# A change to a kernel

A Trainium2 kernel in raw Bass. Each change is traced through the code before it is run; then its result is given, and at the end why.

## The inputs

From the reference program:

~~~python
kernel_name = 'mk_gnn_resnorm_d2_gnn_r32_619fd0'
~~~

The reference program's inputs, by name, type and shape:

~~~text
x: float32 [3125, 128]
src: int32 [100000]
dst: int32 [100000]
edge_weight: float32 [100000]
L0_gnn_Wm: float32 [257, 128]
L0_gnn_bm: float32 [128]
L0_gnn_W1: float32 [256, 128]
L0_gnn_b1: float32 [128]
L0_gnn_W2: float32 [128, 128]
L0_gnn_b2: float32 [128]
L1_gnn_W1l: float32 [256, 128]
L1_gnn_b1l: float32 [256]
L1_gnn_W1r: float32 [256, 128]
L1_gnn_W2l: float32 [128, 256]
L1_gnn_b2l: float32 [128]
L1_gnn_W2r: float32 [128, 256]
~~~

## The kernel

This version passes the check below. Parts that the changes do not touch are left out, as marked.

~~~python
import concourse.bass as bass
from concourse import mybir
from contextlib import ExitStack
P = 128
N = 3125
F = 128
HID2 = 256
E = 100000
NT = -(-N // P)
LASTN = N - (NT - 1) * P
SB = 256
NS = -(-E // SB)
# ... lines 13 to 19 left out
AW = N + W
AWORDS = NT * AW // 2
HR = 4
GR = 4
# ... lines 24 to 37 left out
STEP = -(-P // ROWS)
OWN = tuple(range(STEP + 6, NG - 2, STEP))
MERGED = 22 * P
ORDER = (0, 1, 2, 3, 4, 5, 6)
PAIRS = [(t, min(2, NT - t)) for j in ORDER for t in range(4 * j, min(4 * j + 4, NT), 2)]
PAIR_STARTS = [t for t, m in PAIRS]
SOURCES = [h for t, m in PAIRS for h in range(t, t + m)]
CHUNKS = ((0, 4), (4, 8), (8, 12), (12, 16), (16, 20), (20, 23), (23, NT))
MOST = 18
CR = 8
WIDE = 8
PICKS = ((17, 7), (28, 17), (37, 28), (48, 37), (60, 50), (80, 71), (93, 85))
PICKED = tuple(g for g, _ in PICKS)
CENTER = 1562
SPLITS = ((3, 0, 8), (4, 8, 16), (5, 16, 24), (5, 24, NT))
HOTS = 4
ROW = AW // 2
SPARE = 801
NODES = "a source node, which is below N"
STARTS = "a superbatch's first destination node, which is below N"
def size(t):
    return LASTN if t == NT - 1 else P
def last_group(t):
    return min(NG - 1, 8 * t + 9)
def turn(t):
    return NG if t == NT - 1 else last_group(t)
def span(j):
    return (512 * j, 512 * j + 512) if j < 5 else (2560, MERGED) if j == 5 else (MERGED, N)
def columns(j):
    return CHUNKS[j][0] * P, min(CHUNKS[j][1] * P, N)
def parts_of(j):
    t0, t1 = CHUNKS[j]
    whole = min(t1, NT - 1) - t0
    return [(t0, whole, P)] + ([(NT - 1, 1, LASTN)] if t1 == NT else [])
def plan():
    made = []
    for p in range(4):
        s = 32 * p + 38
        for q in range(p):
            made.append((s, p, 4 * q, 4 * q + 4, True))
            s += 2
        s = max(s, 32 * p + 49)
        for j in range(p + 1):
            made.append((s, j, 4 * p, 4 * p + 4, j == 0))
            s += 2
    for j in range(4):
        made.append((162 + j, j, 16, 18, j == 0))
    for q in range(4):
        made.append((166 + 2 * q, 4, 4 * q, 4 * q + 4, True))
    for j in range(4):
        made.append((177 + j, j, 18, 20, j == 0))
    made.append((181, 4, 16, 20, True))
    for n, q in enumerate((4, 0, 1, 2, 3)):
        made.append((183 + n, 5, 4 * q, 4 * q + 4, n > 0))
    for j in range(6):
        made.append((190 + j, j, 20, LATE, j == 0))
# ... lines 94 to 100 stand in the diff
def landings(g):
    return sum(0 if i in PICKED else 4 - (i in OWN) for i in range(g % GR, g + 1, GR))
def hots(k):
    return [(i, h) for i, (g, a) in enumerate(PICKS) if a <= k < g
            for h in range(NT * (k - a) // (g - a), NT * (k - a + 1) // (g - a))]
def picked_before(k):
    return max([g for g in PICKED if g < k], default=-1)
def supers(g):
    return range(2 * g, min(2 * g + 2, NS))
def edges(g):
    return len(supers(g)) * SB
def gnn_kernel(nc, x, src, dst, w, Wm, bm, W1, b1, W2, b2, W1lT, b1l, W1rT, W2lT, b2l, W2rT, out):
    f32, i32, bf16, f16, f32r = mybir.dt.float32, mybir.dt.int32, mybir.dt.bfloat16, mybir.dt.float16, mybir.dt.float32r
    ALU, ACT = mybir.AluOpType, mybir.ActivationFunctionType
    def dram(name, shape, dt=f32):
        return nc.dram_tensor(name, shape, dt, kind="Internal").ap()
    zs_d = dram("zs_d", [NT * P, F])
    x1_d = dram("x1_d", [NT * P, F])
    r_d = dram("r_d", [NT * P, F])
    g_d = dram("g_d", [NT * P, F])
    parts_d = dram("parts_d", [NT * P, 3 * F], bf16)
    zr_d = dram("zr_d", [2 * P, NT * P])
    scale_d = dram("scale_d", [1, NT * P])
    mask_d = dram("mask_d", [1, EW + SB], bf16)
    wp_d = dram("wp_d", [9, EW], bf16)
    ww_d = dram("ww_d", [3, F], bf16)
    run_d = dram("run_d", [EW, F])
    ctx = ExitStack()
    with ctx:
        def sb(name, shape, dt=f32):
            return ctx.enter_context(nc.sbuf_tensor(name, shape, dt))
        def sem(name):
            return ctx.enter_context(nc.semaphore(name))
        def carve(base, *shapes):
            at, views = 0, []
            for dt, *dims in shapes:
                words = 1
                for d in dims:
                    words *= d
                words = -(-words // 2) if dt in (bf16, f16) else words
                v = base[:, at:at + words]
                v = v if dt == f32 else v.bitcast(dt)
                n = 1
                for d in dims:
                    n *= d
                v = v[:, 0:n]
                if len(dims) == 2:
                    v = v.rearrange("p (a b) -> p a b", b=dims[1])
                if len(dims) == 3:
                    v = v.rearrange("p (a b c) -> p a b c", b=dims[1], c=dims[2])
                if len(dims) == 4:
                    v = v.rearrange("p (a b c d) -> p a b c d", b=dims[1], c=dims[2], d=dims[3])
                at += words
                views.append(v)
            assert at <= base.shape[1], (at, base.shape)
            return views
        ident = sb("ident", [P, P])
        ones_b = sb("ones_b", [P, P], bf16)
        first_n = sb("first_n", [P, 8], i32)
        eps = sb("eps", [P, 1])
        large = sb("large", [P, 1], i32)
        cols = sb("cols", [P, 5])
        b2_c = sb("b2_c", [P, F])
        ww9 = sb("ww9", [P, F], bf16)
        w1a, w1b, wc, w2 = (sb(n, [P, F]) for n in ("w1a", "w1b", "wc", "w2"))
        w1r = sb("w1r", [P, HID2])
        st = sb("st", [P, 2, 6])
        mv = sb("mv", [P, 2, 2])
        sd = sb("sd", [P, 2])
        rs = sb("rs", [P, 2])
        bm_c, b1_c, c0_c, b1l_c = cols[:, 0:1], cols[:, 1:2], cols[:, 2:3], cols[:, 3:5]
        node_c = sb("node_c", [P, NT])
        adj_at = -(-nc.sbuf_base // 32) * 32
        adj_w = sb("adj_w", [P, AWORDS])
        adj = adj_w[:, :].bitcast(bf16).rearrange("p (h n) -> p h n", n=AW)
        (xin, xT, zs_s, dst_i, src_i, w_s, dst_f, src_f, hi_i, hi_f, lo_f, rel, key_f, ends_f, key3_f, key2_f, res,
         wp_s, mask_s, io_i, num_i, num_f, dn_i, dn_f, bad, over, wd, wdT, ww_row, ww_res, ww_p, none_s, count_e, all_i) = carve(
            adj_w,
            (f32, NT, F), (f32, NT * P), (f32, NT, F),
            (i32, BB, SB), (i32, BB, SB), (f32, BB, SB), (f32, BB, SB), (f32, BB, SB), (i32, BB, SB), (f32, BB, SB),
            (f32, BB, SB), (f32, BB, SB), (f32, BB, SB), (f32, BB, SB), (f32, BB, SB), (f32, BB, P), (f32, BB, SB),
            (bf16, 3, BB, SB), (bf16, BB, SB),
            (i32, 512), (i32, BB), (f32, BB), (i32, BB), (f32, BB), (f32, 6, BB), (f32, 5), (f32, F), (f32, F),
            (f32, F), (f32, F), (bf16, 3, F), (bf16, 2), (f32, BB), (i32, NT))
        high_at, low_at = ROW - 2 * F, ROW - F
        zs_raw = adj_w.rearrange("p (h n) -> p h n", n=ROW)[:, :, low_at:ROW]
        zs_r = [nc.alloc_sbuf_tensor_at(f"zs_r{n}", [P, (h1 - h0) * ROW], f32r, offset=adj_at + 4 * h0 * ROW)[:, :]
                .rearrange("p (h n) -> p h n", n=ROW) for n, (_, h0, h1) in enumerate(SPLITS)]
        zs_high = [z[:, :, high_at:low_at] for z in zs_r]
        zs_low = [z[:, :, low_at:ROW] for z in zs_r]
        def spare(row, n, lead=0):
            return slice(row * ROW + SPARE + lead, row * ROW + SPARE + lead + n)
        key_i = adj_w[:, spare(0, 512)].bitcast(i32)
        key_w = adj_w[:, spare(1, 512)]
        keys = [adj_w[:, spare(2, 256, 256 * i)].bitcast(f16) for i in range(2)]
        hot_b = [adj_w[:, spare(3 + i // 2, 256, 256 * (i % 2))].bitcast(bf16) for i in range(HOTS)]
        hot_r = [nc.alloc_sbuf_tensor_at(f"hot_r{i}", [P, 512], f32r, offset=adj_at + 32 * ((ROW * (5 + i) + SPARE) // 8))[:, :]
                 for i in range(HOTS)]
        AREA = 15776
        area_at = -(-nc.sbuf_base // 32) * 32
        area = sb("area", [P, AREA])
        (aggT, xr0, xTt, _, tmp, hT, pt, zr, xr1, edge,
         src_n, lo_n, key_n, key3_n, key2_n, gring, hot_l, hot_d, hot_x, S, St, mask, sel, i_key, i_hi, i_rel, quad, raw_w) = carve(
            area,
            (f32, AW), (f32, F), (f32, P), (bf16, P), (f32, P), (f32, P), (bf16, 3, F), (f32, 2, P), (f32, P), (bf16, WR, 512),
            (i32, 2, NS), (f32, 2, NS), (f32, 2, NS), (bf16, 2, 2 * NG), (bf16, NS + 1),
            (f32, GR * 4, F),
            (bf16, HR, 2, P), (bf16, HR, 2, COLS), (bf16, HR, NT + 1),
            (f32, 2, 512), (f32, 512), (bf16, MR, 512), (f32, 2, 2, 2, W),
            (f16, COLS + 1), (bf16, NT + 1), (bf16, W + 1), (bf16, 4, 3 * F), (f32, 1024))
        raw_l = raw_w.rearrange("p (a b) -> p a b", b=512)
        quads = quad, raw_w[:, 0:6 * F].bitcast(bf16).rearrange("p (a b) -> p a b", b=3 * F)
        own = raw_w[:, 6 * F:8 * F].rearrange("p (a f) -> p a f", f=F)
        ws = quad.rearrange("p a b -> p (a b)").bitcast(f32)[:, 0:F]
        def raw(g):
            return aggT[:, 512 * g:512 * g + 512] if g < 3 else raw_l[:, g - 3, :]
# ... lines 217 to 228 stand in the diff
            (bf16, NT, 3 * F), (bf16, NT - 20, 3 * F), (f32, 2, 512), (f32, 2, 2, 512), (f32, HID2), (f32, 512),
            (f32, 512), (f32, 2, 2, F))
        G_AT = AW + 5 * F + 512 + 2 * HID2
        RING_AT = G_AT + NT * 3 * F // 2
        def rounded(name, shape, at):
            return nc.alloc_sbuf_tensor_at(name, shape, f32r, offset=-(-(area_at + 4 * at) // 32) * 32)
        g_most = rounded("g_most", [P, MOST, 2, F], G_AT)
        g_few = rounded("g_few", [P, NT - MOST, 2, F], 0)
        counts = rounded("counts", [P, CR, 512], RING_AT)
        def g_of(h):
            n = SOURCES.index(h)
            return g_most[:, n] if n < MOST else g_few[:, n - MOST]
        def g_pair(n):
            t, m = PAIRS[n]
            at = SOURCES.index(t)
            return g_most[0:size(t), at:at + m] if at < MOST else g_few[0:size(t), at - MOST:at - MOST + m]
        w2lr, scT = (w2_0, w2_1), (sc_0, sc_1)
        def x1g(n):
            return (x1_0, x1_1)[n % 4 // 2][:, n % 2]
        def part(h):
            return gparts[:, h, :] if h < 20 else late[:, h - 20, :]
        def x_rows(t):
            return (xr0, xr1)[t % 2]
        zr_last = gparts[:, 20:22, :].rearrange("p a b -> p (a b)").bitcast(f32)[:, 0:HID2].rearrange("p (a b) -> p a b", b=P)
        def zr_of(t):
            return zr_last if t == NT - 1 else zr
        hT_last = gparts[:, NT - 2, :].bitcast(f32)[:, 0:F]
        def hid(t):
            return hT_last if t == NT - 1 else hT
        (_, ev0, yv0, st2, mv2, sd2, rs2) = carve(
            area, (f32, (NT - MOST) * 2 * F + 8), (f32, 512), (f32, 4, F), (f32, 2, 4, 6), (f32, 2, 4, 2), (f32, 2, 4), (f32, 2, 4))
        (_, yv1, ev1) = carve(area, (f32, G_AT - 2 * HID2 - 512), (f32, 4, F), (f32, 512))
        ev, yv = (ev0, ev1), (yv0, yv1)
        def rx(j):
            return (x1_0, x1_1)[j % 2].rearrange("p a b f -> p (a b) f")
        (q_idx, q_mask, q_wp, q_on, q_rows, q_S, q_carry, q_out, node_i, node, q_dst_i, q_dst, q_junk, q_acc, q_cnt, q_has, q_scl,
         q_end, q_e, q_x, q_xT, q_a, q_aT, q_h, q_y, q_o, q_r, q_wd, q_w1l, q_w2l, q_w2r, q_bm, q_b2l, q_one) = carve(
            adj_w,
            (i32, 2), (bf16, SB), (bf16, SB), (f32, SB), (f32, 2, F), (f32, SB), (f32, 1), (f32, 2, P), (i32, NT), (f32, NT),
            (i32, SB), (f32, SB), (f32, 2 * NT, SB), (f32, 2, NT), (f32, 2, NT), (f32, NT), (f32, NT),
            (i32, NT), (f32, F), (f32, F), (f32, P), (f32, F), (f32, P), (f32, 2, P), (f32, F), (f32, F), (f32, F),
            (f32, F), (f32, HID2), (f32, 2, F), (f32, 2, F), (f32, F), (f32, F), (f32, P))
        bank = [ctx.enter_context(nc.psum_tensor(f"bank{i}", [P, 512], f32)) for i in range(8)]
        T_BANK, S_BANK, L_BANK, A_BANK, M0, M1 = bank[0:2], bank[2], bank[3], bank[4:6], bank[6], bank[7]
        clean, consts, order = sem("clean"), sem("consts"), sem("order")
        l_x = [sem(f"l_x{i}") for i in range(4)]
        l_src, l_dst, l_w, l_next, l_starts, l_ws, l_par, l_ww = (
            sem(n) for n in ("l_src", "l_dst", "l_w", "l_next", "l_starts", "l_ws", "l_par", "l_ww"))
        l_first = sem("l_first")
        src_f_ready, src_T, src_ready = sem("src_f_ready"), sem("src_T"), sem("src_ready")
        dst_f_ready, rows_ready = sem("dst_f_ready"), [sem(f"row_ready{i}") for i in range(4)]
        nat_T, nat_sb = sem("nat_T"), sem("nat_sb")
        w_high, w_rest, w_mid, w_ready0, w_ready = (sem(n) for n in ("w_high", "w_rest", "w_mid", "w_ready0", "w_ready"))
        ww_ready, ww_stored = sem("ww_ready"), sem("ww_stored")
        x_T, x_sb, zs_ps, zs_sb, zs_st = sem("x_T"), sem("x_sb"), sem("zs_ps"), sem("zs_sb"), sem("zs_st")
# ... lines 284 to 298 left out
        deg_ps, deg_sb, scale_sb, scale_st = (sem(n) for n in ("deg_ps", "deg_sb", "scale_sb", "scale_st"))
# ... lines 300 to 359 left out
        def _(sp):
# ... lines 361 to 373 left out
                sp.wait_ge(zs_sb, j + 1)
                if size(t) == P:
                    sp.dma_start(tiled(zs_d, t, m), zs_s[:, t:t + m, :]).then_inc(zs_st, 16)
                else:
                    sp.dma_start(zs_d[t * P:N, :], zs_s[0:LASTN, t, :]).then_inc(zs_st, 16)
            def store_weights(c, stored):
                n = BLAST if c == BB - 1 else P
                for j in range(3):
                    sp.dma_start(wp_d[3 * j:3 * j + 3, c * P * SB:(c * P + n) * SB].rearrange("i (q e) -> q i e", e=SB),
                                 wp_s[0:n, :, c, :]).then_inc(stored, 16)
            sp.wait_ge(mask_ready, 1)
            sp.dma_start(mask_d[0:1, 0:1], none_s[0:1, 0:1]).then_inc(mask_st, 16)
            for c in range(BB):
                n = BLAST if c == BB - 1 else P
                sp.dma_start(mask_d[0, 1 + c * P * SB:1 + (c * P + n) * SB].rearrange("(q e) -> q e", e=SB),
                             mask_s[0:n, c, :]).then_inc(mask_st, 16)
            store_rows(0)
            store_rows(1)
            sp.wait_ge(ww_ready, 1)
            sp.dma_start(ww_d.rearrange("a f -> (a f)").rearrange("(o n) -> o n", o=1),
                         ww_p[0:1, :, :].rearrange("p a f -> p (a f)")).then_inc(ww_stored, 16)
            store_rows(2)
            store_rows(3)
            sp.wait_ge(w_ready0, 1)
            store_weights(0, wp_st0)
            store_rows(4)
            sp.wait_ge(ww_stored, 16)
            for j in range(3):
                sp.dma_start(ww9[3 * j:3 * j + 3, :], ww_d[j:j + 1, :].broadcast_to([3, F])).then_inc(l_ww, 16)
            store_rows(5)
            store_rows(6)
            def load_edges(g):
                n, i = edges(g), g % MR
                if g >= MR:
                    sp.wait_ge(scanned, g - MR + 1)
                sp.dma_start(mask[:, i, 0:n], mask_d[0:1, 512 * g:512 * g + n].broadcast_to([P, n])).then_inc(l_mask[i], 16)
                if g >= WR:
                    sp.wait_ge(t_ps, g - WR + 1)
                sp.dma_start(wp9[:, g % WR, 0:n], wp_d[:, 512 * g:512 * g + n]).then_inc(l_wp[g % WR], 16)
            sp.wait_ge(mask_st, 16 * (BB + 1))
            sp.wait_ge(wp_st0, 48)
            load_edges(0)
            load_edges(1)
            sp.wait_ge(w_ready, 1)
            for c in range(1, BB):
                store_weights(c, wp_st)
            def usual():
                def load_quad(n, stored):
                    _, _, h0, h1, _ = PIECES[LOADS[n]]
                    if n >= 2:
                        sp.wait_ge(piece_ps, LOADS[n - 1])
                    sp.wait_ge(x1_st, 32 * stored)
                    sp.dma_start(quads[n % 2][:, 0:h1 - h0, :], tiled(parts_d, h0, h1 - h0)).then_inc(l_quad[n % 2], 16)
                def load_tile(t):
                    if t >= 2:
                        sp.wait_ge(y_sb, t - 1)
# ... lines 430 to 436 stand in the diff
                    sp.dma_start(x1_d[t * P:t * P + k, :], hid(t)[0:k, :]).then_inc(x1_st, 16)
                    if t < NT - 2:
                        sp.wait_ge(parts_sb, t + 1)
                        sp.dma_start(parts_d[t * P:t * P + k, :], pt[0:k, :, :].rearrange("p a f -> p (a f)")).then_inc(x1_st, 16)
                def store_zr(t):
                    k = size(t)
                    sp.wait_ge(zr_sb, t + 1)
                    sp.dma_start(zr_d.rearrange("(a p) n -> p a n", p=P)[:, :, t * P:t * P + k], zr_of(t)[:, :, 0:k]).then_inc(zr_st, 16)
                nodes = []
                def own_rows(k):
                    for i, g in enumerate(OWN):
                        at = (4 * g + 3) * P
                        if k == g - STEP - 2:
                            if i >= 2:
                                sp.wait_ge(t_ps, OWN[i - 2] + 1)
                            sp.dma_start(own_r[:, i % 2, 0:P], src[at:at + P].rearrange("(o e) -> o e", o=1)).then_inc(l_own_r, 16)
                        for r in range(max(0, (k - g + STEP) * ROWS), min(P, (k - g + STEP + 1) * ROWS)):
                            if r == 0:
                                sp.wait_ge(l_own_r, 16 * (i + 1))
                            if r % LOAD == 0:
                                nodes[:] = nc.values_load_multi_w_load_instructions(
                                    own_r[:, i % 2, r:r + LOAD], engines=[mybir.EngineType.SP], min_val=0, max_val=N - 1,
                                    skip_runtime_bounds_check_because=NODES)[1]
                            sp.dma_start(own[r:r + 1, i % 2, :], zs_d[bass.ds(nodes[r % LOAD], 1), :]).then_inc(l_own[i % 2], 16)
                def load_key(i):
                    g = PICKED[i]
                    if i:
                        sp.wait_ge(key_float, i)
                    sp.dma_start(key_i, src[512 * g:512 * g + 512].rearrange("(o e) -> o e", o=1).broadcast_to([P, 512])).then_inc(l_key, 16)
                def load_sources():
                    sp.wait_ge(nat_sb, 7)
                    sp.wait_ge(wc_sb, 1)
                    sp.dma_start(zs_raw[:, 0:NT - 1, :], tiled(zs_d, 0, NT - 1)).then_inc(l_zs, 16)
                    sp.dma_start(zs_raw[0:LASTN, NT - 1, :], zs_d[(NT - 1) * P:N, :]).then_inc(l_zs, 16)
                sp.wait_ge(wp_st, 48 * (BB - 1))
                sp.wait_ge(zs_st, 16 * NX)
                for k in range(NG + 5):
                    if 2 <= k < NG:
                        load_edges(k)
                    if k == 2:
                        load_sources()
                    for i, (g, a) in enumerate(PICKS):
                        if k == a - 4:
                            load_key(i)
                    own_rows(k)
                    for t in tiles(k, 0):
                        load_tile(t)
                    for t in tiles(k, 12):
                        store_x1(t)
                    for t in tiles(k, 16):
                        store_zr(t)
                    if k - 2 in DEGREE_SLOTS:
                        store_scale(DEGREE_SLOTS.index(k - 2))
                    for n, c in enumerate(LOADS):
                        if PIECES[c][0] - 1 == k:
                            load_quad(n, len([t for t in range(NT) if turn(t) + 12 <= k]))
# ... lines 493 to 503 left out
                sp.wait_ge(scale_st, 16 * 6)
# ... lines 505 to 507 left out
                def load_scale(i):
# ... lines 509 to 511 left out
                    if j >= 5:
                        sp.wait_ge(scale_st, 16 * NBL)
                    sp.dma_start(scT[i % 2][:, 0:width(j)],
                                 scale_d[0:1, 512 * j:512 * j + width(j)].broadcast_to([P, width(j)])).then_inc(l_sc[i % 2], 16)
# ... lines 516 to 561 left out
                def load_scales(j):
# ... lines 563 to 565 left out
                    sp.dma_start(scT[j % 2][:, 0:b - a], scale_d[0:1, a:b].broadcast_to([P, b - a])).then_inc(l_s2[j % 2], 16)
# ... lines 567 to 659 left out
        def _(act):
# ... lines 661 to 700 left out
            def copy_raw(g):
                act.wait_ge(raw_ps, g + 1)
                nc.scalar.copy(raw(g), L_BANK[:, :]).then_inc(raw_sb, 1)
# ... lines 704 to 722 left out
            def usual():
                starts = []
                def adjacent(g):
                    for s in supers(g):
# ... lines 727 to 734 left out
                        nc.scalar.copy(adj[:, :, bass.ds(at, W)], A_BANK[s % 2][:, 0:COLS].rearrange("p (h w) -> p h w", w=W))
# ... lines 736 to 805 left out
                def cast(u):
# ... lines 807 to 812 left out
                    nc.scalar.copy(counts[0:size(SOURCES[i]), u % CR, 0:b - a], adj[0:size(SOURCES[i]), SOURCES[i], a:b]).then_inc(cast_act, 1)
# ... lines 814 to 869 left out
        def _(pool):
# ... lines 871 to 893 left out
            def usual():
                for g in range(RAW, NG):
                    gathers(g)
                def cast(u):
# ... lines 898 to 906 left out
                    nc.gpsimd.tensor_copy(counts[0:size(SOURCES[i]), u % CR, 0:b - a], adj[0:size(SOURCES[i]), SOURCES[i], a:b]).then_inc(cast_pool, 1)
# ... lines 908 to 942 left out
        def _(dve):
# ... lines 944 to 953 left out
            nc.vector.memset(ones_b[:, :], 1.0)
# ... lines 955 to 1009 left out
            rows_out(5)
            nc.vector.scalar_tensor_tensor(key3_f[:, :, :], rel[:, :, :], 1.0, ends_f[:, :, :], ALU.add, ALU.mult).then_inc(rows_ready[2], 1)
            rows_out(6)
            link(nc.vector.tensor_tensor(key2_f[:, :, :], dst_f[:, :, P:SB], after.broadcast_to([P, BB, P]), ALU.is_equal))
            nc.vector.scalar_tensor_tensor(key2_f[:, :, :], hi_f[:, :, P:SB], 1.0, key2_f[:, :, :], ALU.add, ALU.mult).then_inc(rows_ready[3], 1)
            middle = dst_f[:, :, P - 1:P]
            nc.vector.tensor_tensor(bad[:, 0, :].unsqueeze(2), after, first, ALU.subtract)
            nc.vector.tensor_tensor(bad[:, 1, :].unsqueeze(2), middle, first, ALU.is_le)
            nc.vector.tensor_tensor(bad[:, 2, :].unsqueeze(2), middle, after, ALU.is_ge)
            nc.vector.tensor_tensor(bad[:, 3, :].unsqueeze(2), first, num_f[:, :].unsqueeze(2), ALU.is_lt)
            nc.vector.scalar_tensor_tensor(bad[:, 5, :].unsqueeze(2), first, 2.0 * SLACK, num_f[:, :].unsqueeze(2), ALU.subtract, ALU.is_gt)
            link(nc.vector.tensor_scalar(over[0:1, 2:3], dst_f[0:1, 0, 0:1], 0.0, None, ALU.is_gt))
            nc.vector.tensor_tensor(bad[:, 4, :], bad[:, 0, :], count_e[:, :], ALU.is_gt)
            link(nc.vector.tensor_scalar(bad[:, 0, :], bad[:, 0, :], float(W - 1), None, ALU.is_gt))
            nc.vector.tensor_reduce(over[:, 0:1], bad[:, :, 0:BB - 1], mybir.AxisListType.XY, ALU.add)
            link(nc.vector.tensor_reduce(over[0:BLAST, 1:2], bad[0:BLAST, :, BB - 1:BB], mybir.AxisListType.XY, ALU.add))
            link(nc.vector.tensor_reduce(over[:, 3:4], over[:, 0:3], mybir.AxisListType.X, ALU.add))
            nc.vector.tensor_scalar(over[:, 3:4], over[:, 3:4], 1.0, None, ALU.min).then_inc(bad_ready, 1)
            dve.wait_ge(bad_ps, 1)
            nc.vector.tensor_copy(large[0:1, 0:1], bank[4][0:1, 0:1]).then_inc(large_ready, 1)
            dve.wait_ge(wc_ps, 1)
            nc.vector.tensor_tensor(c0_c, bank[5][:, 256:257], b1_c, ALU.add)
            nc.vector.tensor_tensor(wc[:, :], bank[5][:, P:2 * P], w1a[:, :], ALU.add).then_inc(wc_sb, 1)
            dve.wait_ge(nat_sb, 7)
            def usual():
                def one_hots(g):
                    for s in supers(g):
                        if s >= HR:
                            dve.wait_ge(ae_ps, s - HR + 2)
                        r = s % HR
                        for u in range(2):
                            nc.vector.tensor_scalar(hot_l[:, r, u, :], i_key[:, 0:P], lo_n[:, u, s:s + 1], None, ALU.is_equal)
                            nc.vector.tensor_scalar(hot_d[:, r, u, :], i_key[:, 0:COLS], key_n[:, u, s:s + 1], None, ALU.is_equal)
                        nc.vector.tensor_scalar(hot_x[:, r, 0:NT], i_hi[:, 0:NT], key2_n[:, s:s + 1], None, ALU.is_equal).then_inc(made, 1)
                def pick(g):
                    if g >= 2:
                        dve.wait_ge(ae_ps, 2 * (g - 1))
                    lasts = key3_n[:, :, 2 * g:2 * g + 2].unsqueeze(3).broadcast_to([P, 2, 2, W])
                    near = i_rel[:, 0:W].unsqueeze(1).unsqueeze(1).broadcast_to([P, 2, 2, W])
                    nc.vector.tensor_tensor(sel[:, g % 2, :, :, :], near, lasts, ALU.is_equal).then_inc(picked, 1)
                def scan(g):
                    n = edges(g)
                    dve.wait_ge(t_ps, g + 1)
                    dve.wait_ge(l_mask[g % MR], 16 * (g // MR + 1))
                    if g:
                        dve.wait_ge(scanned, g)
                    nc.vector.tensor_tensor_scan(S[:, g % 2, 0:n], mask[:, g % MR, 0:n], (L_BANK if g in PICKED else T_BANK[g % 2])[:, 0:n],
                                                 S[:, (g + 1) % 2, 511:512] if g else 0.0, ALU.min, ALU.max).then_inc(scanned, 1)
                def add_piece(c, j, first):
                    a, b = span(j)
                    acc, made_by = aggT[:, a:b], (bank[0] if j == 6 else L_BANK)
                    dve.wait_ge(piece_ps, c + 1)
                    if c:
                        dve.wait_ge(acc_sb, c)
                    if first:
                        nc.vector.tensor_copy(acc, made_by[:, 0:b - a]).then_inc(acc_sb, 1)
# ... lines 1066 to 1080 stand in the diff
                    if 0 < t < NT - 1:
                        dve.wait_ge(x1_st, 32 * t)
                        dve.wait_ge(parts_sb, t)
                        dve.wait_ge(x1T_sb, t)
                    nc.vector.tensor_scalar(hid(t)[:, 0:k], M0[:, 0:k], c0_c, 0.0, ALU.add, ALU.max).then_inc(hid_sb, 1)
                def stats(t):
                    k = size(t)
                    y = tmp[0:k, :]
                    dve.wait_ge(o_ps, t + 1)
                    if t:
                        dve.wait_ge(parts_sb, t)
                    nc.vector.tensor_tensor(y, M0[0:k, 2 * P:2 * P + F], x_rows(t)[0:k, :], ALU.add).then_inc(y_sb, 1)
                    dve.wait_ge(y_sb, t + 1)
                    link(nc.vector.tensor_tensor(y, y, b2_c[0:k, :], ALU.add))
                    link(nc.vector.bn_stats(st[0:k, 0, :], y))
                    nc.vector.bn_aggr(mv[0:k, 0, :], st[0:k, 0, :]).then_inc(var_sb, 1)
                def normed(t):
                    k = size(t)
                    dve.wait_ge(sd_sb, t + 1)
                    link(nc.vector.reciprocal(rs[0:k, 0:1], sd[0:k, 0:1]))
                    nc.vector.tensor_scalar(hid(t)[0:k, :], tmp[0:k, :], mv[0:k, 0, 0:1], rs[0:k, 0:1], ALU.subtract, ALU.mult).then_inc(x1_sb, 1)
                def three_parts(t):
                    k = size(t)
                    p, rest = (pt[0:k] if t < NT - 2 else part(t)[0:k, :].rearrange("p (a f) -> p a f", f=F)), tmp[0:k, :]
                    if t >= NT - 2:
                        dve.wait_ge(ae_ps, NS)
                    dve.wait_ge(x1_sb, t + 1)
                    link(nc.vector.tensor_copy(p[:, 0, :], hid(t)[0:k, :]))
                    link(nc.vector.tensor_tensor(rest, hid(t)[0:k, :], p[:, 0, :], ALU.subtract))
                    link(nc.vector.tensor_copy(p[:, 1, :], rest))
                    nc.vector.tensor_tensor(p[:, 2, :], rest, p[:, 1, :], ALU.subtract).then_inc(parts_sb, 1)
                def low_part(n, h0, h1):
                    dve.wait_ge(zs_high_sb, n + 1)
                    k = size(h0)
                    nc.vector.tensor_tensor(zs_low[n][0:k], zs_raw[0:k, h0:h1, :], zs_high[n][0:k].bitcast(f32), ALU.subtract).then_inc(zs_low_sb, 1)
                def key_of(i):
                    dve.wait_ge(key_float, i + 1)
                    nc.vector.tensor_scalar(keys[i % 2], key_w, float(CENTER), None, ALU.subtract).then_inc(keyed, 1)
                def make_hot(i, h):
                    u = NT * i + h
                    dve.wait_ge(keyed, i + 1)
                    if u >= HOTS:
                        dve.wait_ge(hot_cast, u - HOTS + 1)
                    nc.vector.tensor_scalar(hot_b[u % HOTS], keys[i % 2], node_c[:, h:h + 1], None, ALU.is_equal).then_inc(hot_made, 1)
                for k in range(SLOTS):
                    if k < NG:
                        scan(k)
                    for c, s, j, h0, h1, _ in pieces(k, 1) + pieces(k):
                        if (s if j == 5 else s + (h1 - h0) // 2 - 1) == k:
                            add_piece(c, j, j not in [p[1] for p in PIECES[:c]])
                    if slots(k, 1) is not None:
                        pick(k - 1)
                        one_hots(k - 1)
                    for t in tiles(k, 9):
                        three_parts(t)
                    for t in tiles(k, 8):
# ... lines 1137 to 1186 left out
                def cast(u):
# ... lines 1188 to 1193 left out
                    nc.vector.tensor_copy(counts[0:size(SOURCES[i]), u % CR, 0:b - a], adj[0:size(SOURCES[i]), SOURCES[i], a:b]).then_inc(cast_dve, 1)
# ... lines 1195 to 1235 left out
                def result(j):
                    dve.wait_ge(z_sd, j + 1)
                    for t, m, k in parts_of(j):
                        o = t - CHUNKS[j][0]
                        last = nc.vector.reciprocal(rs2[0:k, j % 2, o:o + m], sd2[0:k, j % 2, o:o + m])
# ... lines 1241 to 1261 left out
            def general():
# ... lines 1263 to 1299 left out
                def normal(at, k, sums):
# ... lines 1301 to 1305 left out
                    nc.vector.reciprocal(rs[0:k, 0:1], sd[0:k, 0:1]).then_inc(q_dve, 1)
# ... lines 1307 to 1322 left out
                nc.vector.reciprocal(q_scl[:, :], q_scl[:, :]).then_inc(q_dve, 1)
# ... lines 1324 to 1357 left out
        def _(pe):
# ... lines 1359 to 1380 left out
            def natural(n, rows, u):
# ... lines 1382 to 1386 left out
                for c in range(BB):
                    last = nc.tensor.transpose(b[:, c * P:(c + 1) * P], rows[:, c, u * P:(u + 1) * P], ident[:, :])
# ... lines 1389 to 1395 left out
            def raw_T(g):
# ... lines 1397 to 1400 left out
                for b in range(4):
                    last = nc.tensor.transpose(L_BANK[:, b * P:(b + 1) * P], gring[:, g % GR * 4 + b, :], ident[:, :])
                last.then_inc(raw_ps, 1)
            def rows_T(g):
                n, o = edges(g), T_BANK[g % 2]
                pe.wait_ge(l_wp[g % WR], 16 * (g // WR + 1))
                if g in PICKED:
                    nc.tensor.matmul(L_BANK[:, :], ww9[0:9, :], wp9[:, g % WR, 0:n], start=False, stop=True).then_inc(t_ps, 1)
# ... lines 1409 to 1413 left out
                else:
                    pe.wait_ge(landed[g % GR], 16 * (landings(g) - 4 + n // P))
                    for b in range(n // P):
                        rows = gring[:, g % GR * 4 + b, :]
                        if g in OWN and b == 3:
                            i = OWN.index(g)
                            pe.wait_ge(l_own[i % 2], 16 * P * (i // 2 + 1))
                            rows = own[:, i % 2, :]
                        last = nc.tensor.matmul(o[:, b * P:(b + 1) * P], rows, ident[:, :],
# ... lines 1423 to 1436 left out
            natural(6, key2_f, 0)
            raw_T(2)
            pe.wait_ge(zs_sb, NX)
            pe.wait_ge(bad_ready, 1)
            nc.tensor.matmul(bank[4][0:1, 0:1], over[:, 3:4], over[:, 4:5], start=True, stop=True).then_inc(bad_ps, 1)
            pe.wait_ge(l_par, 16 * 10)
            nc.tensor.transpose(bank[5][:, 0:P], wd[:, :], ident[:, :]).then_inc(wd_T, 1)
            pe.wait_ge(wd_sb, 1)
            nc.tensor.matmul(bank[5][:, P:2 * P], wdT[:, :], w1b[:, :], start=True, stop=True)
            nc.tensor.matmul(bank[5][:, 2 * P:2 * P + 1], w1b[:, :], bm_c, start=True, stop=True).then_inc(wc_ps, 1)
            pe.wait_ge(nat_sb, 7)
            pe.wait_ge(wc_sb, 1)
            pe.wait_ge(large_ready, 1)
            pe.wait_ge(l_ww, 64)
            rows_T(0)
            rows_T(1)
            raw_T(3)
            def usual():
                def products(g):
                    n = edges(g)
                    pe.wait_ge(scanned, g + 1)
                    for b in range(n // P):
                        last = nc.tensor.transpose(S_BANK[:, b * P:(b + 1) * P], S[:, g % 2, b * P:(b + 1) * P], ident[:, :])
                    last.then_inc(sT_ps, 1)
                def adjacent(g):
                    pe.wait_ge(made, supers(g)[-1] + 1)
                    for s in supers(g):
                        o, r, q = A_BANK[s % 2], s % HR, (s - 1) % HR
                        if s >= 2:
                            pe.wait_ge(ae_sb, s - 1)
                        for u in range(2):
                            last = nc.tensor.matmul(o[:, 0:COLS], hot_l[:, r, u, :], hot_d[:, r, u, :], start=u == 0,
                                                    stop=u == 1 and s == 0)
                        if s:
                            last = nc.tensor.matmul(o[:, 0:COLS].rearrange("p (h w) -> p h w", w=W)[:, :, 0], hot_l[:, q, 1, :],
                                                    hot_x[:, q, 0:NT], start=False, stop=True)
                    pe.wait_ge(st_sb, g + 1)
                    for s in supers(g):
                        o = A_BANK[s % 2]
                        for u in range(2):
                            b = s % 2 * 2 + u
                            last = nc.tensor.matmul(o[:, 384:384 + WIDE * W].rearrange("p (n w) -> p n w", w=W), St[:, b * P:(b + 1) * P],
                                                    sel[:, g % 2, u, s % 2, :].unsqueeze(1).broadcast_to([P, WIDE, W]),
                                                    start=u == 0, stop=u == 1)
                        last.then_inc(ae_ps, 1)
                def x_turned(t):
                    k = size(t)
                    pe.wait_ge(l_xr[t % 2], 16 * (t // 2 + 1))
                    if t:
                        pe.wait_ge(xr_sb, t)
                    if t >= 2:
                        pe.wait_ge(zr_sb, t - 1)
                    nc.tensor.transpose(M1[:, P:P + k], x_rows(t)[0:k, :], ident[0:k, 0:k]).then_inc(xr_ps, 1)
                def degree(j, h0, h1):
                    a, b = span(j)
                    if h0 == 0:
# ... lines 1493 to 1500 stand in the diff
                    k = size(t)
                    pe.wait_ge(xr_sb, t + 1)
                    pe.wait_ge(ae_sb, supers(last_group(t))[-1] + 1)
                    if t:
                        pe.wait_ge(y_sb, t)
                        pe.wait_ge(x1T_sb, t - 1 if t == NT - 1 else t)
                    nc.tensor.matmul(M0[:, 0:k], wc[:, :], xTt[:, 0:k], start=True, stop=False)
                    nc.tensor.matmul(M0[:, 0:k], w1b[:, :], aggT[:, t * P:t * P + k], start=False, stop=True).then_inc(v_ps, 1)
                def outputs(t):
                    k = size(t)
                    pe.wait_ge(hid_sb, t + 1)
                    if t:
                        pe.wait_ge(y_sb, t)
                    nc.tensor.matmul(M0[0:k, 2 * P:2 * P + F], hid(t)[:, 0:k], w2[:, :], start=True, stop=True).then_inc(o_ps, 1)
                def x1_transposed(t):
                    k = size(t)
                    pe.wait_ge(x1_sb, t + 1)
                    pe.wait_ge(y_sb, min(t + 1, NT - 1) + (t >= NT - 2))
                    if t:
                        pe.wait_ge(x1T_sb, t)
                    nc.tensor.transpose(M0[:, 384:384 + k], hid(t)[0:k, :], ident[0:k, 0:k]).then_inc(x1_T, 1)
                def roots(t):
                    k = size(t)
                    pe.wait_ge(x1T_sb, t + 1)
                    pe.wait_ge(xr_sb, min(t + 2, NT))
                    if t:
                        pe.wait_ge(zr_sb, t)
                    for a in range(2):
                        last = nc.tensor.matmul(M1[:, (2 + a) * P:(2 + a) * P + k], w1r[:, a * P:(a + 1) * P], zr_of(t)[:, 0, 0:k], start=True, stop=True)
                    last.then_inc(zr_ps, 1)
                def products_of(o, a, b, h, row, start, stop):
                    k = size(h)
                    for i in range(3):
                        last = nc.tensor.matmul(o[:, 0:b - a], row[0:k, i * F:(i + 1) * F], adj[0:k, h, a:b],
                                                start=start and i == 0, stop=stop and i == 2)
                    return last
                def half_piece(c, j, h0, h1, at):
                    n = len([i for i in LOADS if i <= c]) - 1
                    if at == h0:
                        pe.wait_ge(l_quad[n % 2], 16 * (n // 2 + 1))
                        pe.wait_ge(scanned, picked_before(PIECES[c][0]) + 1)
                        pe.wait_ge(ae_sb, supers(last_group(span(j)[1] // P - 1))[-1] + 1)
                        if c:
                            pe.wait_ge(acc_sb, c)
                        rows = len([k for k in DEGREE_SLOTS if k < PIECES[c][0]])
                        if rows:
                            pe.wait_ge(deg_sb, rows)
                    for h in (at, at + 1):
                        last = products_of(L_BANK, *span(j), h, quads[n % 2][:, h - h0, :], h == h0, h == h1 - 1)
                    if at + 2 == h1:
                        last.then_inc(piece_ps, 1)
                def pick_rows(i, h):
                    u, n = NT * i + h, size(h)
                    if h == 0:
                        g, a = PICKS[i]
# ... lines 1556 to 1562 left out
                        rows = len([d for d in DEGREE_SLOTS if d < a])
                        if rows:
                            pe.wait_ge(deg_sb, rows)
                    pe.wait_ge(hot_cast, u + 1)
                    at = [b for b, (_, h0, h1) in enumerate(SPLITS) if h0 <= h < h1][0]
                    for part_of in (zs_high[at], zs_low[at]):
                        last = nc.tensor.matmul(L_BANK[:, :], part_of[0:n, h - SPLITS[at][1], :], hot_r[u % HOTS][0:n, :],
                                                start=h == 0 and part_of is zs_high[at], stop=False)
                    last.then_inc(hot_used, 1)
                def drain_piece(h0, h1):
                    for h in range(h0, h1):
                        if h in (0, 8, 16):
                            pe.wait_ge(l_parts[h // 8], 32 if h == 16 else 16)
                        last = products_of(bank[0], *span(6), h, part(h), h == 0, h == LATE - 1)
# ... lines 1577 to 1586 left out
                for k in range(SLOTS):
# ... lines 1588 to 1612 left out
                    for at, j, h0, h1 in DEGREES:
# ... lines 1614 to 1631 left out
                def hidden(i):
                    n = width(ORDER[i])
                    pe.wait_ge(l_tail, 80)
                    pe.wait_ge(deg_sb, NBL)
# ... lines 1636 to 1761 left out
~~~

## The check

Each version is built for the chip and then run in the instruction-level simulator with its race detector on. The run must end, and the outputs must be finite and agree with the reference within bounds. A version can fail by a data race, a semaphore race, a deadlock, NaN or inf, wrong values, a read of memory that it has not written, or a refusal by the build. The simulator fills memory that was never written with NaN and refuses most reads of bytes that still belong to an earlier tile. The race detector takes semaphore waits and drains, with what follows from them, as order. Queue order serves between TensorE's matmuls and transposes, except in the row-tile case below; on another engine it does not order a compute instruction's write after an earlier compute instruction's read, whatever the distance. It also counts as data races, when nothing orders them, two engines on one PSUM bank and 32-partition quadrant, reads included; two matmuls from different row tiles of one tiling mode into one bank and quadrant; and two Pool instructions in which different Q7 cores both read or both write the same 16 partitions, the cores being counted from each operand's start partition. A wait on an engine's compute instruction covers its earlier compute instructions. Most reads of SBUF or PSUM bytes last written under another tensor's name are refused, padding included.

## Change 1, to the kernel above

~~~diff
--- before.py
+++ after.py
@@ -94,7 +94,7 @@
     return made
 PIECES = plan()
 LOADS = [c for c, p in enumerate(PIECES) if p[4]]
-DEGREES = [(32 * p + 61 + i, p, 5 * i, 5 * i + 5) for p in range(4) for i in range(5)]
+DEGREES = [(32 * p + 61 + i, p, 9 * i, min(9 * i + 9, NT)) for p in range(4) for i in range(3)]
 DEGREES += [(174, 4, 0, 8), (175, 4, 8, 16), (176, 4, 16, NT), (188, 5, 0, NT), (NG + 3, 6, 0, NT)]
 DEGREE_SLOTS = [k for k, _, _, h1 in DEGREES if h1 == NT]
 DRAIN = ((NG + 2, 0, 4), (NG + 5, 4, 8), (NG + 6, 8, 12), (NG + 8, 12, 18), (NG + 9, 18, LATE))
@@ -217,12 +217,16 @@
         wp9 = edge[0:9]
         d0_r = edge[64:65].bitcast(i32).rearrange("p a b -> p (a b)")
         own_r = edge[96:97].bitcast(i32)
-        def scale_row(j):
-            n = span(j)[1] - span(j)[0]
-            if j < 5:
-                return edge[32:33].bitcast(f32).rearrange("p a b -> p (a b)")[:, 0:n]
-            at = 6 * F if j == 5 else 1024 - 349
-            return raw_w[32:33, at:at + n]
+        def strips(j):
+            a, b = span(j)
+            n = 3 if j == 6 else 4
+            return n, (b - a) // n
+        def degree_rows(j):
+            if j < 4:
+                at = 24 * ROW + (SPARE if j < 3 else ROW - P)
+                return adj_w[:, at:at + P]
+            at = 6 * F if j == 5 else 7 * F
+            return raw_w[:, at:at + F]
         (_, x1_0, b2b, _, w1l, w2_0, gparts, late, zrT, hB, w2_1, sc_0, sc_1, x1_1) = carve(
             area,
             (f32, AW), (f32, 2, 2, F), (f32, F), (f32, 512), (f32, HID2), (f32, HID2),
@@ -430,7 +434,9 @@
                     sp.dma_start(x_rows(t)[0:size(t), :], x[t * P:t * P + size(t), :]).then_inc(l_xr[t % 2], 16)
                 def store_scale(j):
                     sp.wait_ge(scale_sb, j + 1)
-                    sp.dma_start(scale_d[0:1, span(j)[0]:span(j)[1]], scale_row(j)).then_inc(scale_st, 16)
+                    n, w = strips(j)
+                    rows = degree_rows(j)[0:32 * n, 0:w].rearrange("(q r) c -> q r c", r=32)[:, 0, :]
+                    sp.dma_start(scale_d[0:1, span(j)[0]:span(j)[1]].rearrange("o (q c) -> (o q) c", c=w), rows).then_inc(scale_st, 16)
                 def store_x1(t):
                     k = size(t)
                     sp.wait_ge(x1_sb, t + 1)
@@ -1066,15 +1072,16 @@
                     else:
                         nc.vector.tensor_tensor(acc, made_by[:, 0:b - a], acc, ALU.add).then_inc(acc_sb, 1)
                 def degree_row(j):
+                    n, w = strips(j)
                     dve.wait_ge(deg_ps, j + 1)
-                    if j and j != 5:
-                        dve.wait_ge(scale_st, 16 * j)
-                    row = scale_row(j)
-                    nc.vector.tensor_scalar(row, L_BANK[32:33, 0:span(j)[1] - span(j)[0]], 1.0, None, ALU.max).then_inc(deg_sb, 1)
+                    if j in (1, 2, 6):
+                        dve.wait_ge(scale_st, 16 * min(j, 5))
+                    nc.vector.tensor_scalar(degree_rows(j)[0:32 * n, 0:w], L_BANK[0:32 * n, 0:w], 1.0, None, ALU.max).then_inc(deg_sb, 1)
                 def scale_from(j):
+                    n, w = strips(j)
                     dve.wait_ge(deg_sb, j + 1)
-                    row = scale_row(j)
-                    nc.vector.reciprocal(row, row).then_inc(scale_sb, 1)
+                    rows = degree_rows(j)[0:32 * n, 0:w]
+                    nc.vector.reciprocal(rows, rows).then_inc(scale_sb, 1)
                 def hidden(t):
                     k = size(t)
                     dve.wait_ge(v_ps, t + 1)
@@ -1493,8 +1500,11 @@
                         pe.wait_ge(scanned, picked_before(DEGREE_SLOTS[j] + 1) + 1)
                         pe.wait_ge(ae_sb, NS if j == 6 else supers(last_group(b // P - 1))[-1] + 1)
                         pe.wait_ge(acc_sb, len([p for p in PIECES if p[0] < DEGREE_SLOTS[j]]))
+                    n, w = strips(j)
                     for h in range(h0, h1):
-                        last = nc.tensor.matmul(L_BANK[:, 0:b - a], ones_b[:, :], adj[:, h, a:b], start=h == 0, stop=h == NT - 1)
+                        for q in range(n):
+                            last = nc.tensor.matmul(L_BANK[32 * q:32 * q + 32, 0:w], ones_b[:, 0:32], adj[:, h, a + w * q:a + w * q + w],
+                                                    start=h == 0, stop=h == NT - 1, tile_position=(0, 32 * q))
                     if h1 == NT:
                         last.then_inc(deg_ps, 1)
                 def values(t):
~~~

### Trace

1. Hunks in order.
 - DEGREES: for spans 0..3 the row sums go from five slots to three (61+32p to 63+32p).
 - `scale_row` (one partition of `edge` or `raw_w`) becomes `strips` and `degree_rows`, in `adj_w` for j<4 and in `raw_w` for j≥4.
 - `store_scale` stores n strips from partitions 0, 32, 64, 96.
 - `degree_row` and `scale_from` work on 32n partitions by w columns, and the `scale_st` waits shrink to j in (1, 2, 6).
 - The PE `degree` issues n column tiles into `L_BANK`.

2. Slots. Each p gives h ranges 0..9, 9..18, 18..25. All 25 h are covered, and min(27,25)=NT makes the third entry set DEGREE_SLOTS. The slots are 63, 95, 127, 159, then 176, 188, NG+3. With E=100000 and SB=256, NS=391 and NG=196. The piece plan for p=0 has s=49; p=1 has s=81, 83. Whether slots 61..63 meet an open `L_BANK` piece: p=1 begins with s=32+38=70 for one cross piece, then 81. p=0's only diagonal piece, at 49, ends about slot 50. No new slot lies outside the old 61..65, so nothing widens.

3. Strip shapes. Spans 0..4 are 512 wide: n=4, w=128. Span 5 is 256 wide (2560..2816): w=64. Span 6 is 2816..3125, 309 wide: n=3, w=103, and 3*103=309. The store view `(q r) c`, r=32, index 0 takes partitions 0, 32, 64, 96, and the DRAM side is [n, w] in the same order. Shapes agree.

4. PE operands. `ones_b[:, 0:32]` is K=128, M=32, and the output at `L_BANK[32q:32q+32]` starts at the quadrant of tile (0, 32q). Does the start flag of strip q clear strip q-1's sum? The Trainium skill's PSUM page gives the zero region as bank × quadrants written, so each h=0 matmul clears only its own quadrant. All four tiles share one row tile, so the row-tile conflict does not arise. The w fp32 columns fit a bank. Closed.

5. DVE. The PSUM read covers 32n partitions written for columns 0..w; the fp32 output goes to SBUF. `scale_from` waits on deg_sb ≥ j+1 before the in-place reciprocal. Legal.

6. Where do `degree_rows(j)` bytes lie? `adj` is `adj_w` as bf16, row h of AW elements, ROW=AW/2 words. `24*ROW + 801` for 128 words is therefore adj[:, 24, 1602:1858]. For j=3, `24*ROW + ROW - P` is the last 256 bf16 columns of h=24. Row 24 is the last source tile; NT=25. The key and hot spares end at row 8 with lead, so they do not reach row 24. The zs data in row 24 occupies ROW-2F..ROW, and its last use is the pick ending at 93, before slot 159.

7. Who else writes adj[:, 24, 1602:1858]? ACT: `nc.scalar.copy(adj[:, :, bass.ds(at, W)], A_BANK...)` for each superbatch, every h including 24. A superbatch covers about 8 destination nodes, a group about 16, so column 1602 belongs to group about 100 and 1858 to group about 116; `last_group(12)` = 105 agrees.

8. j=0: DVE writes about slot 63, SP stores at k=65, and `degree_row(1)` waits scale_st ≥ 16. Columns 1602 and up are still unused. Clean.

9. j=1: DVE writes at slot about 95. SP issues the store at k=97 (`k - 2 in DEGREE_SLOTS`) after scale_sb ≥ 2. ACT's copy for group about 100 then writes the same bytes. Is it ordered after the DVE write? ACT needs ae_ps, PE needs `made`, and DVE issues that after the degree row, so that pair is ordered. Is it ordered after the DMA's read? Completion shows in scale_st ≥ 32. The printed wait for that value is in `degree_row(2)`, at slot about 127, nearly thirty groups later. SP's later loads follow the issue of the store, not its completion; the Trainium skill's DMA page names the completion semaphore as the ordering a kernel author has. The left-out ACT lines are unchanged from a version whose scale row lay in `edge`, and no printed line ties them to scale_st. The read and the ACT write are likely unordered.

10. j=2, slot 127: DVE waits ae_ps ≥ 250 by one_hots(126), so ACT's groups 100..116 are already in place. The DVE write replaces adj[:, 24, 1602:1858] on all 128 partitions with degrees, then reciprocals. `degree(3)` at 157..159 reads adj[:, 24, 1536:2048], and the late j=3 piece reads h=24 too. Those values are destroyed: ordered, but wrong.

11. j=3: the store goes out at k=161 from the last 256 columns of h=24, roughly 2880 and up. ACT reaches them at group about 180. `degree_row(4)` and `degree_row(5)` no longer wait on scale_st, and the first wait (80) is at j=6. Likely a second pair of the same kind.

12. j=4 at slot 176 writes `raw_w` words 896..1023, which is own[:, 1]. Whether an own-row load is live there depends on ROWS, left out, and on STEP. j=5 uses 768..831 and j=6 reuses 896.. after scale_st ≥ 80, which closes j=4's store.

13. Weighing. Step 9's read against ACT's write is the earliest in program order and likely holds on every schedule. Step 11 repeats it. Step 10 would spoil the numbers even were the races ignored, but it comes later. The forecast is a data race on the `adj_w` bytes of row 24, with wrong values as runner-up.

Verdict before the run: it fails with a data race (chance of passing: 4 in 100).

### Result

The version was refused by the build.

~~~text
AssertionError: Cannot rearrange SBTensorHandle or PSumTensorHandle across different partitions
  line 664, in _: by_shape(sp, usual, general)
  line 340, in by_shape: usual()
  line 495, in usual: store_scale(DEGREE_SLOTS.index(k - 2))
  line 438, in store_scale: rows = degree_rows(j)[0:32 * n, 0:w].rearrange("(q r) c -> q r c", r=32)[:, 0, :]
~~~

## Trying a fix

The message comes from `store_scale`: `degree_rows(j)[0:32 * n, 0:w].rearrange("(q r) c -> q r c", r=32)` splits the partition dimension of an SBUF handle, which is refused. The trace passed this view in step 3 on its shapes alone. The change brought it in because it leaves the strips on partitions 0, 32, 64 and 96 of `degree_rows`. One DMA per strip would cure only the message: it would change every `scale_st` count, and the `adj_w` home of row 24 would still be overwritten or destroy counts, as steps 9 to 11 find; the shortened waits belong to that home. A repair has to supply one contiguous row in a home that `adj` never uses. VectorE already reads each strip out of PSUM, so it can gather the n strips into the former `scale_row` on partition 32. One store with one count of 16 then serves, and the former waits return. The column tiles on TensorE stay.

~~~diff
--- before.py
+++ after.py
@@ -222,10 +222,10 @@
             n = 3 if j == 6 else 4
             return n, (b - a) // n
-        def degree_rows(j):
-            if j < 4:
-                at = 24 * ROW + (SPARE if j < 3 else ROW - P)
-                return adj_w[:, at:at + P]
-            at = 6 * F if j == 5 else 7 * F
-            return raw_w[:, at:at + F]
+        def scale_row(j):
+            n = span(j)[1] - span(j)[0]
+            if j < 5:
+                return edge[32:33].bitcast(f32).rearrange("p a b -> p (a b)")[:, 0:n]
+            at = 6 * F if j == 5 else 1024 - 349
+            return raw_w[32:33, at:at + n]
         (_, x1_0, b2b, _, w1l, w2_0, gparts, late, zrT, hB, w2_1, sc_0, sc_1, x1_1) = carve(
             area,
@@ -435,7 +435,5 @@
                 def store_scale(j):
                     sp.wait_ge(scale_sb, j + 1)
-                    n, w = strips(j)
-                    rows = degree_rows(j)[0:32 * n, 0:w].rearrange("(q r) c -> q r c", r=32)[:, 0, :]
-                    sp.dma_start(scale_d[0:1, span(j)[0]:span(j)[1]].rearrange("o (q c) -> (o q) c", c=w), rows).then_inc(scale_st, 16)
+                    sp.dma_start(scale_d[0:1, span(j)[0]:span(j)[1]], scale_row(j)).then_inc(scale_st, 16)
                 def store_x1(t):
                     k = size(t)
@@ -1075,12 +1073,14 @@
                     n, w = strips(j)
                     dve.wait_ge(deg_ps, j + 1)
-                    if j in (1, 2, 6):
-                        dve.wait_ge(scale_st, 16 * min(j, 5))
-                    nc.vector.tensor_scalar(degree_rows(j)[0:32 * n, 0:w], L_BANK[0:32 * n, 0:w], 1.0, None, ALU.max).then_inc(deg_sb, 1)
+                    if j and j != 5:
+                        dve.wait_ge(scale_st, 16 * j)
+                    row = scale_row(j)
+                    for q in range(n):
+                        last = nc.vector.tensor_scalar(row[:, w * q:w * q + w], L_BANK[32 * q:32 * q + 1, 0:w], 1.0, None, ALU.max)
+                    last.then_inc(deg_sb, 1)
                 def scale_from(j):
-                    n, w = strips(j)
                     dve.wait_ge(deg_sb, j + 1)
-                    rows = degree_rows(j)[0:32 * n, 0:w]
-                    nc.vector.reciprocal(rows, rows).then_inc(scale_sb, 1)
+                    row = scale_row(j)
+                    nc.vector.reciprocal(row, row).then_inc(scale_sb, 1)
                 def hidden(t):
                     k = size(t)
~~~

The store again reads one partition, so no view splits partitions, and each store adds 16 to `scale_st` as the printed waits expect. The row leaves `adj_w`, so both the races and the spoilt counts go. `deg_sb` rises on the last strip and covers the earlier ones. New risks are the VectorE moves from partitions 0, 64 and 96 to partition 32, and `tile_position` in `degree`, which the refused build may not have reached. Neither looks illegal. Chance of passing: 80 in 100.

The patched version passed the check.

The run confirms that the gathered row builds and passes in the simulator; no chip ran the patched version. The patch cures the refusal and keeps the column tiles and slots, but gives up the single wide VectorE instruction and the shortened waits. "A home that `adj` never uses" is too strict: step 8 finds j=0 clean in `adj_w`. One contiguous row is not the only form either: one store per strip, with the `scale_st` counts changed to match, would also avoid the refused view. "Both the races" were only predicted, with ACT lines left out; no run showed them.

## Why change 1 failed

The rule comes from the message: a rearrange of an `SBTensorHandle` or `PSumTensorHandle`, as this raw Bass kernel has them, must leave the partitions whole, and taking `[:, 0, :]` afterwards does not help. Before the change `scale_row` was already a slice of one partition, and its pattern `"p a b -> p (a b)"` regroups only the free dimensions. The other pattern of the store, `"o (q c) -> (o q) c"`, works on a DRAM tensor.

The trace in hindsight. Step 3 went wrong. It wrote "Shapes agree" for the `(q r)` view, checking which partitions result and not whether dim 0 of an SBUF view may be split. The string itself showed the split.

Step 9 called the read and the ACT write likely unordered, and step 13 said this likely holds on every schedule. The refusal came while the program was being built, so no run tested this pair, and the patched version no longer has it or the one in step 11.

Step 10's overwrite follows from the printed lines (not run). Words 801 to 928 of row 24 are columns 1602 to 1857, already filled near slot 127. The patched version lacks it, because `scale_row` lies outside `adj_w`. The step was false that the late j=3 piece reads h=24: `plan` gives it the source tiles 20 to `LATE`, and each entry of `quads` holds four tiles, so it ends at h=23 at the latest. A printed reader of the spoilt counts is `degree(3)`.

Step 11 was false that `degree_row(5)` no longer waits on `scale_st`: the old condition `if j and j != 5` already skipped j=5, and the change drops the waits of j=3 and j=4.

Step 12 was false that `scale_st` ≥ 80 closes j=4's store. Six stores, j=0 to 5, precede j=6 and total 96, so parts of j=5's increment can fill the count. The patched version waits for `16 * j` = 96.

To carry over. When a change adds a rearrange on an SBUF or PSUM view, check that its pattern leaves the partition dimension whole before checking shapes or ordering. When several DMAs share a semaphore, count every increment that can arrive before the wait.
